# A change to a kernel

A Trainium2 kernel in Tile for eight cores. Each change is traced through the code before it is run; then its result is given, and at the end why.

## The inputs

From the reference program:

~~~python
kernel_name = 'mk_adj_ffn_d2_adj_r2_697c00'
~~~

The reference program's inputs, by name, type and shape, before any split over the cores:

~~~text
x: bfloat16 [2048, 256]
adj: bfloat16 [2048, 2048]
L0_ffn_gate_w: bfloat16 [64, 256]
L0_ffn_w1: bfloat16 [64, 256, 128]
L0_ffn_w3: bfloat16 [64, 256, 128]
L0_ffn_w2: bfloat16 [64, 128, 256]
L0_ffn_sw1: bfloat16 [256, 256]
L0_ffn_sw3: bfloat16 [256, 256]
L0_ffn_sw2: bfloat16 [256, 256]
L1_gnn_W_sa: bfloat16 [256, 256]
L1_gnn_a_sa: bfloat16 [1, 512]
L1_gnn_W_gcnb: bfloat16 [256, 256]
L1_gnn_b_gcnb: bfloat16 [256]
L1_gnn_Wa: bfloat16 [1, 512]
L1_gnn_ba: bfloat16 [1]
L1_gnn_Wb: bfloat16 [1, 512]
L1_gnn_bb: bfloat16 [1]
L1_ffn_Wg: bfloat16 [256, 8]
L1_ffn_W1: bfloat16 [8, 256, 256]
L1_ffn_b1: bfloat16 [8, 256]
L1_ffn_W2: bfloat16 [8, 256, 256]
L1_ffn_b2: bfloat16 [8, 256]
L1_ffn_gamma: bfloat16 [8, 256]
L1_ffn_beta: bfloat16 [8, 256]
~~~

## The kernel

This version passes the check below.

~~~python
import numpy as np
import concourse.bass as bass
import concourse.tile as tile
from concourse import mybir
BF = mybir.dt.bfloat16
F32 = mybir.dt.float32
FH = mybir.dt.float16
I32 = mybir.dt.int32
ALU = mybir.AluOpType
ACTF = mybir.ActivationFunctionType
AX = mybir.AxisListType.X
G = [list(range(8))]
CORES = ("core_a", "core_b", "hbm")
C = 24
CL = 12
NP = 96
CAP = 512
SYNC = mybir.DependencyInfo(mybir.DependencyClass.Sync, mybir.DependencyReason.DATA)
def input_shard_spec():
    return {"x": (CORES, None), "adj": (CORES, None)}
def kernel(tc, ins, outs):
    nc = tc.nc
    out = outs[0]
    V, S, T, P, SY = nc.vector, nc.scalar, nc.tensor, nc.gpsimd, nc.sync
    with (
        tc.sbuf_pool(name="w", bufs=1) as wp,
        tc.sbuf_pool(name="sb", bufs=1) as sb,
        tc.sbuf_pool(name="rot", bufs=3) as rot,
        tc.psum_pool(name="ps", bufs=8) as ps,
        tc.manual_schedule(),
    ):
        def bank(dtype=F32):
            return ps.tile([128, 512] if dtype == F32 else [128, 1024], dtype, name="bank")
        ev1 = [sb.tile([128, 8, 258], FH, name=f"ev1{t}") for t in range(2)]
        cnta = sb.tile([128, 8, 64], BF, name="cnta")
        xr = sb.tile([128, 8, 2, 8, C], FH, name="xr")
        yr = [sb.tile([128, 2, 4, 256], BF, name=f"yr{h}") for h in range(2)]
        ev3f = [sb.tile([128, 8, 130], F32, name=f"ev3_{t}") for t in range(2)]
        ev4 = [sb.tile([128, 8, 256], BF, name=f"ev4_{t}") for t in range(2)]
        pid = nc.sync.partition_id()
        x0 = sb.tile([128, 2, 256], BF, name="x0")
        adjn = sb.tile([128, 2, 2048], BF, name="adjn")
        adr = ins["adj"][:, :].rearrange("(t p) j -> p t j", p=128)
        SY.dma_start(out=x0[:], in_=ins["x"][:, :].rearrange("(t p) d -> p t d", p=128))
        for q in range(4):
            (SY if q % 2 else S).dma_start(out=adjn[:, :, q * 512:(q + 1) * 512], in_=adr[:, :, q * 512:(q + 1) * 512])
        cc_ctx = tc.collective(
            replica_groups=G,
            shared_outs=[ev1[0][:], ev1[1][:], cnta[:], xr[:], yr[0][0:NP], yr[1][0:NP], ev3f[0][:], ev3f[1][:], ev4[0][:], ev4[1][:]],
            sems=10,
        )
        cc = cc_ctx.__enter__()
        def gather(i, dst, src):
            inc = cc.remote_dma_broadcast_einops(dst, src, remote_sem=cc.sems[i], repeat="R p f -> S p R f")
            cc.wait_inc(cc.sems[i], inc, acquire=[dst])
        def alltoall(i, dst, src, pattern):
            inc = cc.remote_dma_broadcast_einops(dst, src, remote_sem=cc.sems[i], rearrange=pattern)
            cc.wait_inc(cc.sems[i], inc, acquire=[dst])
        identf = wp.tile([128, 128], F32, name="identf")
        P.memset(identf[:], 0.0)
        P.affine_select(out=identf[:], in_=identf[:], pattern=[[-1, 128]], compare_op=ALU.not_equal, fill=1.0, base=0, channel_multiplier=1)
        ident = wp.tile([128, 128], BF, name="ident")
        V.tensor_copy(out=ident[:], in_=identf[:])
        identh = wp.tile([128, 128], FH, name="identh")
        V.tensor_copy(out=identh[:], in_=identf[:])
        ones = wp.tile([128, 128], BF, name="ones")
        V.memset(ones[:], 1.0)
        iotaW = wp.tile([128, 512], BF, name="iotaW")
        V.memset(iotaW[:], 1.0)
        nhalf = wp.tile([128, 16], F32, name="nhalf")
        V.memset(nhalf[:], -0.5)
        mine1 = [sb.tile([128, 258], FH, name=f"mine1{t}") for t in range(2)]
        for tt in range(2):
            V.memset(mine1[tt][:, 256:258], 1.0)
        warm = wp.tile([128, 4], F32, name="warm")
        S.activation(out=warm[:, 0:1], in_=nhalf[:, 0:1], func=ACTF.Exp)
        def keep_warm(n):
            pt = bank()
            for _ in range(n):
                T.matmul(pt[:], lhsT=ident[:], rhs=iotaW[:], start=True, stop=True)
        def stats(src, name):
            st = rot.tile([128, 6], F32, name="bnst")
            mv = sb.tile([128, 2], F32, name=name + "mv")
            ve = sb.tile([128, 1], F32, name=name + "ve")
            rstd = sb.tile([128, 1], F32, name=name + "rs")
            V.bn_stats(out=st[:], in_=src)
            V.bn_aggr(out=mv[:], in_=st[:])
            V.tensor_scalar(out=ve[:], in0=mv[:, 1:2], scalar1=1e-5, scalar2=None, op0=ALU.add)
            P.tensor_tensor(out=rstd[:], in0=ve[:], in1=nhalf[:, 0:1], op=ALU.pow)
            return mv, rstd
        def normalize(dst, src, ms):
            V.tensor_scalar(out=dst, in0=src, scalar1=ms[0][:, 0:1], scalar2=ms[1][:], op0=ALU.subtract, op1=ALU.mult)
        ms = [stats(x0[:, tt, :], f"l0{tt}") for tt in range(2)]
        for tt in range(2):
            normalize(mine1[tt][:, 0:256], x0[:, tt, :], ms[tt])
            gather([0, 9][tt], ev1[tt][:], mine1[tt][:])
        sent1 = wp.tile([128, 1], F32, name="sent1")
        gate1 = P.memset(sent1[:], 0.0)
        upper = wp.tile([128, 128], BF, name="upper")
        P.affine_select(out=upper[:], in_=ones[:], pattern=[[1, 128]], compare_op=ALU.is_gt, fill=0.0, base=0, channel_multiplier=-1)
        iotaC = wp.tile([128, C, 8], BF, name="iotaC")
        P.iota(iotaC[:], pattern=[[1, C], [0, 8]], base=1, channel_multiplier=0, allow_small_or_imprecise_dtypes=True)
        first = []
        def load(name, shape, view, t=None):
            t = wp.tile(shape, BF, name=name) if t is None else t
            d = SY.dma_start(out=t[:] if not isinstance(t, bass.AP) else t, in_=view)
            if not first:
                tc.add_manual_dep(d.ins, gate1.ins.name, SYNC, reason="behind the first gather")
                first.append(d)
            return t
        kp = "(k p) n -> p k n"
        gw = load("gw", [64, 256], ins["L0_ffn_gate_w"][:, :])
        rows = wp.tile([24, 128], BF, name="rows")
        load("", None, ins["L1_ffn_b1"][:, :].rearrange("e (k h) -> (e k) h", h=128), rows[0:16, :])
        load("", None, ins["L1_gnn_Wa"][:, :].rearrange("o (k h) -> (o k) h", h=128), rows[16:20, :])
        load("", None, ins["L1_gnn_Wb"][:, :].rearrange("o (k h) -> (o k) h", h=128), rows[20:24, :])
        wsa = load("wsa", [128, 2, 256], ins["L1_gnn_W_sa"][:, :].rearrange(kp, p=128))
        abc = load("abc", [128, 512], ins["L1_gnn_a_sa"][:, :].broadcast_to([128, 512]))
        tri = nc.inline_tensor(np.tril(np.ones((8, 8), np.float32), -1), name="tri")
        prev = wp.tile([128, 8], F32, name="prev")
        SY.dma_start(out=prev[:], in_=tri[bass.ds(pid, 1), :].broadcast_to([128, 8]))
        fw2 = load("fw2", [128, 8, 2, 256], ins["L1_ffn_W2"][:, :, :].rearrange("e (k p) h -> p e k h", p=128))
        sw1 = load("sw1", [128, 2, 256], ins["L0_ffn_sw1"][:, :].rearrange("(p k) n -> p k n", k=2))
        sw3 = load("sw3", [128, 2, 256], ins["L0_ffn_sw3"][:, :].rearrange("(p k) n -> p k n", k=2))
        w1 = load("w1", [128, 8, 2, 128], ins["L0_ffn_w1"][bass.ds(pid * 8, 8), :, :].rearrange("e (p k) h -> p e k h", k=2))
        w3 = load("w3", [128, 8, 2, 128], ins["L0_ffn_w3"][bass.ds(pid * 8, 8), :, :].rearrange("e (p k) h -> p e k h", k=2))
        w2 = load("w2", [128, 8, 256], ins["L0_ffn_w2"][bass.ds(pid * 8, 8), :, :].rearrange("e p d -> p e d"))
        sw2 = load("sw2", [128, 2, 256], ins["L0_ffn_sw2"][:, :].rearrange(kp, p=128))
        wg = wp.tile([128, 2, 258], BF, name="wg")
        load("", None, ins["L1_gnn_W_gcnb"][:, :].rearrange(kp, p=128), wg[:, :, 0:256])
        brow = wp.tile([1, 258], BF, name="brow")
        load("", None, ins["L1_gnn_b_gcnb"][:].unsqueeze(0), brow[:, 0:256])
        load("", None, ins["L1_gnn_ba"][:].unsqueeze(0), brow[:, 256:257])
        load("", None, ins["L1_gnn_bb"][:].unsqueeze(0), brow[:, 257:258])
        fwg = load("fwg", [128, 2, 8], ins["L1_ffn_Wg"][:, :].rearrange(kp, p=128))
        fb2 = load("fb2", [8, 256], ins["L1_ffn_b2"][:, :])
        fbeta = load("fbeta", [8, 256], ins["L1_ffn_beta"][:, :])
        fw1 = load("fw1", [128, 8, 2, 256], ins["L1_ffn_W1"][:, :, :].rearrange("e (k p) h -> p e k h", p=128))
        fgam = load("fgam", [128, 8, 256], ins["L1_ffn_gamma"][:, :].unsqueeze(0).broadcast_to([128, 8, 256]))
        adjT = sb.tile([128, 16, 256], BF, name="adjT")
        maskP = sb.tile([128, 16, 256], BF, name="maskP", tag="mN")
        for q in range(4):
            pt = bank(BF)
            for kk in range(4):
                for tt in range(2):
                    k = q * 4 + kk
                    T.transpose(pt[:, kk * 256 + tt * 128: kk * 256 + tt * 128 + 128], adjn[:, tt, k * 128:(k + 1) * 128], ident[:])
            S.copy(out=adjT[:, q * 4:(q + 1) * 4, :].rearrange("p k i -> p (k i)"), in_=pt[:])
            V.tensor_single_scalar(out=maskP[:, q * 4:(q + 1) * 4, :], in_=adjT[:, q * 4:(q + 1) * 4, :], scalar=0.0, op=ALU.is_gt)
        junk = [sb.tile([128, 2048], BF, name=f"junk{t}", tag=f"he{t}") for t in range(2)]
        cnt = sb.tile([128, 2], F32, name="cnt")
        asum = sb.tile([128, 2], F32, name="asum")
        rsq = sb.tile([128, 2], F32, name="rsq")
        rdeg = sb.tile([128, 2], F32, name="rdeg")
        arat = sb.tile([128, 2], F32, name="arat")
        for tt in range(2):
            V.tensor_scalar(out=junk[0][:], in0=adjn[:, tt, :], scalar1=0.0, scalar2=0.0, op0=ALU.is_gt, op1=ALU.add, accum_out=cnt[:, tt:tt + 1])
            S.activation(out=junk[1][:], in_=adjn[:, tt, :], func=ACTF.Identity, accum_out=asum[:, tt:tt + 1])
        V.tensor_scalar(out=cnt[:], in0=cnt[:], scalar1=1e-24, scalar2=None, op0=ALU.max)
        P.tensor_tensor(out=rsq[:], in0=cnt[:], in1=nhalf[:, 0:2], op=ALU.pow)
        V.tensor_tensor(out=rdeg[:], in0=cnt[:], in1=rsq[:], op=ALU.mult)
        V.tensor_tensor(out=rdeg[:], in0=rdeg[:], in1=asum[:], op=ALU.add)
        V.reciprocal(out=rdeg[:], in_=rdeg[:])
        V.tensor_tensor(out=arat[:], in0=rdeg[:], in1=rsq[:], op=ALU.mult)
        pa = [bank() for _ in range(2)]
        pm = [bank() for _ in range(2)]
        def mix(t, tt):
            for r in range(8):
                k = 2 * r + t
                for pb, w in ((pa, adjT), (pm, maskP)):
                    T.matmul(pb[tt][:, 0:256], lhsT=w[:, k, tt * 128:(tt + 1) * 128], rhs=ev1[t][:, r, 0:256], start=(t == 0 and r == 0), stop=(t == 1 and r == 7))
        for t in range(2):
            for tt in range(2):
                mix(t, tt)
        gsu = wp.tile([64, 1], F32, name="gsu")
        gwc = wp.tile([64, 256], FH, name="gwc")
        S.activation(out=gwc[:], in_=gw[:], func=ACTF.Identity, scale=1.0 / 256, accum_out=gsu[:])
        V.tensor_scalar(out=gwc[:], in0=gw[:], scalar1=gsu[:], scalar2=None, op0=ALU.subtract)
        gwT = wp.tile([128, 2, 64], FH, name="gwT")
        pt = bank(FH)
        for k in range(2):
            T.transpose(pt[:, k * 64:(k + 1) * 64], gwc[:, k * 128:(k + 1) * 128], identh[0:64, 0:64])
        S.copy(out=gwT[:].rearrange("p k e -> p (k e)"), in_=pt[:, 0:128])
        ws = wp.tile([128, 8, 2], F32, name="ws")
        def mean_w2(e):
            for k in range(2):
                jk = rot.tile([128, 256], BF, name="jk", bufs=1)
                S.activation(out=jk[:], in_=fw2[:, e, k, :], func=ACTF.Identity, scale=1.0 / 256, accum_out=ws[:, e, k:k + 1])
        def centre(e, eng=None):
            for k in range(2):
                (eng or V).tensor_scalar(out=fw2[:, e, k, :], in0=fw2[:, e, k, :], scalar1=ws[:, e, k:k + 1], scalar2=1.0, op0=ALU.subtract, op1=ALU.mult)
        rT = wp.tile([128, 24], BF, name="rT")
        pt = bank(BF)
        T.transpose(pt[:, 0:24], rows[:], ident[0:24, 0:24])
        V.tensor_copy(out=rT[:], in_=pt[:, 0:24])
        vf = wp.tile([128, 2, 2], F32, name="vf")
        for k in range(2):
            for j in range(2):
                jv = rot.tile([128, 256], F32, name="rf", bufs=4)
                V.tensor_tensor(out=jv[:], in0=wsa[:, k, :], in1=abc[:, j * 256:(j + 1) * 256], op=ALU.mult)
                V.tensor_reduce(out=vf[:, k, j:j + 1], in_=jv[:], axis=AX, op=ALU.add)
        vh = wp.tile([128, 2, 4], BF, name="vh")
        vl = wp.tile([128, 2, 4], BF, name="vl")
        V.tensor_copy(out=vh[:, :, 0:2], in_=vf[:])
        V.tensor_copy(out=vh[:, :, 2], in_=rT[:, 18:20])
        V.tensor_copy(out=vh[:, :, 3], in_=rT[:, 22:24])
        V.memset(vl[:], 0.0)
        V.tensor_tensor(out=vl[:, :, 0:2], in0=vf[:], in1=vh[:, :, 0:2], op=ALU.subtract)
        vbh = wp.tile([128, 2, 128], BF, name="vbh")
        vbl = wp.tile([128, 2, 128], BF, name="vbl")
        V.tensor_copy(out=vbh[:], in_=vh[:, :, 0:1].broadcast_to([128, 2, 128]))
        V.tensor_copy(out=vbl[:], in_=vl[:, :, 0:1].broadcast_to([128, 2, 128]))
        for e in range(3):
            mean_w2(e)
        x1 = [sb.tile([128, 256], F32, name=f"x1{t}") for t in range(2)]
        x1h = [sb.tile([128, 256], FH, name=f"x1h{t}") for t in range(2)]
        xn1 = [sb.tile([128, 256], FH, name=f"xn1{t}") for t in range(2)]
        xR1 = sb.tile([128, 2, 256], FH, name="xR1")
        xT1 = sb.tile([128, 2, 256], FH, name="xT1")
        top = [sb.tile([128, 8], F32, name=f"top{t}") for t in range(2)]
        A = [sb.tile([128, 64], BF, name=f"A{t}") for t in range(2)]
        nrs = [sb.tile([128, 1], F32, name=f"nrs{t}") for t in range(2)]
        nmr = [sb.tile([128, 1], F32, name=f"nmr{t}") for t in range(2)]
        pl = [None, None]
        def lnT(src, dst, tt, xT, inter):
            pt = bank(FH)
            for k in range(2):
                T.transpose(pt[:, k * 128:(k + 1) * 128], dst[:, (slice(k, 256, 2) if inter else slice(k * 128, (k + 1) * 128))], identh[:])
            S.copy(out=xT[:, :, tt * 128:(tt + 1) * 128], in_=pt[:, 0:256].rearrange("p (k t) -> p k t", k=2))
        ms = [None, None]
        u1 = [rot.tile([128, 256], F32, name="rf", bufs=4) for _ in range(2)]
        for tt in range(2):
            V.scalar_tensor_tensor(out=u1[tt][:], in0=pm[tt][:, 0:256], scalar=arat[:, tt:tt + 1], in1=x0[:, tt, :], op0=ALU.mult, op1=ALU.add)
            V.scalar_tensor_tensor(out=x1h[tt][:], in0=pa[tt][:, 0:256], scalar=rdeg[:, tt:tt + 1], in1=u1[tt][:], op0=ALU.mult, op1=ALU.add)
            lnT(None, x1h[tt], tt, xR1, False)
            pl[tt] = bank()
            for k in range(2):
                T.matmul(pl[tt][:, 0:64], lhsT=xR1[:, k, tt * 128:(tt + 1) * 128], rhs=gwT[:, k, :], start=(k == 0), stop=(k == 1))
            ms[tt] = stats(x1h[tt][:], f"l1{tt}")
            P.tensor_scalar(out=nrs[tt][:], in0=ms[tt][1][:], scalar1=-1.0, scalar2=1.0, op0=ALU.mult, op1=ALU.mult)
            P.tensor_tensor(out=nmr[tt][:], in0=ms[tt][0][:, 0:1], in1=nrs[tt][:], op=ALU.mult)
            V.max(out=top[tt][:], in_=pl[tt][:, 0:64])
            V.tensor_scalar(out=A[tt][:], in0=pl[tt][:, 0:64], scalar1=top[tt][:, 1:2], scalar2=None, op0=ALU.is_ge)
            keep_warm(4)
        for tt in range(2):
            S.activation(out=xn1[tt][:], in_=x1h[tt][:], func=ACTF.Identity, scale=ms[tt][1][:], bias=nmr[tt][:])
        pp = bank()
        T.matmul(pp[:, 0:64], lhsT=upper[:], rhs=A[0][:], start=True, stop=True)
        T.matmul(pp[:, 64:128], lhsT=upper[:], rhs=A[1][:], start=True, stop=False)
        T.matmul(pp[:, 64:128], lhsT=ones[:], rhs=A[0][:], start=False, stop=True)
        T.matmul(pp[:, 128:192], lhsT=ones[:], rhs=A[0][:], start=True, stop=False)
        T.matmul(pp[:, 128:192], lhsT=ones[:], rhs=A[1][:], start=False, stop=True)
        posf = sb.tile([128, 2, 64], BF, name="posf")
        cntb = sb.tile([128, 64], BF, name="cntb")
        Pm = [sb.tile([128, 2, 8, CL, 8], BF, name=f"Pm{t}") for t in range(2)]
        for tt in range(2):
            V.scalar_tensor_tensor(out=posf[:, tt, :], in0=pp[:, tt * 64:(tt + 1) * 64], scalar=1.0, in1=A[tt][:], op0=ALU.add, op1=ALU.mult)
        S.copy(out=cntb[:], in_=pp[:, 128:192])
        gather(1, cnta[:], cntb[:])
        def onehot(dst, tt, ch, scale=None):
            pv = posf[:, tt, :].rearrange("p (s e) -> p s e", e=8).unsqueeze(2).broadcast_to([128, 8, CL, 8])
            V.tensor_tensor(out=dst, in0=iotaC[:, ch * CL:(ch + 1) * CL, :].unsqueeze(1).broadcast_to([128, 8, CL, 8]), in1=pv, op=ALU.is_equal)
        for ch in range(2):
            for tt in range(2):
                onehot(Pm[tt][:, ch], tt, ch)
        sg = sb.tile([128, 2, 64], F32, name="sg")
        for tt in range(2):
            S.activation(out=sg[:, tt, :], in_=pl[tt][:, 0:64], func=ACTF.Exp, scale=nrs[tt][:])
        xg = sb.tile([128, 8, 2, 8, C], FH, name="xg")
        keep_warm(3)
        for ch in range(2):
            for s4 in range(2):
                for kd in range(2):
                    pg = bank()
                    for tt in range(2):
                        T.matmul(pg[:, 0:384], lhsT=xn1[tt][:, kd:256:2], rhs=Pm[tt][:, ch, 4 * s4:4 * s4 + 4].rearrange("p s l e -> p (s l e)"), start=(tt == 0), stop=(tt == 1))
                    src = pg[:, 0:384].rearrange("p (s c e) -> p s e c", s=4, e=8)
                    (V.tensor_copy if ch == 1 and kd == 1 else S.copy)(out=xg[:, 4 * s4:4 * s4 + 4, kd, :, ch * CL:(ch + 1) * CL], in_=src)
                    if ch == 0 and kd == 1:
                        V.scalar_tensor_tensor(out=x1[s4][:], in0=pa[s4][:, 0:256], scalar=rdeg[:, s4:s4 + 1], in1=u1[s4][:], op0=ALU.mult, op1=ALU.add)
        alltoall(2, xr[:].rearrange("p r k e c -> p r (k e c)"), xg[:].rearrange("p r k e c -> p r (k e c)"), "R p S f -> S p R f")
        V.tensor_scalar(out=sg[:], in0=sg[:], scalar1=1.0, scalar2=None, op0=ALU.add)
        V.reciprocal(out=sg[:], in_=sg[:])
        ssum = sb.tile([128, 2], F32, name="ssum")
        for tt in range(2):
            V.tensor_tensor(out=sg[:, tt, :], in0=sg[:, tt, :], in1=A[tt][:], op=ALU.mult)
        V.tensor_reduce(out=ssum[:], in_=sg[:], axis=AX, op=ALU.add)
        V.tensor_scalar(out=ssum[:], in0=ssum[:], scalar1=1e-20, scalar2=0.4, op0=ALU.add, op1=ALU.mult)
        V.reciprocal(out=ssum[:], in_=ssum[:])
        mxf = sb.tile([128, 1], F32, name="mxf")
        V.tensor_reduce(out=mxf[:], in_=cntb[:], axis=AX, op=ALU.max)
        mxi = sb.tile([128, 1], I32, name="mxi")
        V.tensor_copy(out=mxi[:], in_=mxf[:])
        offm = sb.tile([128, 8, 64], BF, name="offm")
        P.tensor_tensor(out=offm[:], in0=cnta[:], in1=prev[:].unsqueeze(2).broadcast_to([128, 8, 64]), op=ALU.mult)
        off = sb.tile([128, 64], F32, name="off")
        V.tensor_reduce(out=off[:], in_=offm[:].rearrange("p r e -> p e r"), axis=AX, op=ALU.add)
        gpos = sb.tile([128, 2, 64], F32, name="gpos")
        V.tensor_tensor(out=gpos[:], in0=posf[:], in1=off[:].unsqueeze(1).broadcast_to([128, 2, 64]), op=ALU.add)
        Wt = sb.tile([128, 2, 64], BF, name="Wt")
        V.scalar_tensor_tensor(out=sg[:], in0=gpos[:], scalar=float(CAP), in1=sg[:], op0=ALU.is_le, op1=ALU.mult)
        V.tensor_tensor(out=Wt[:], in0=sg[:], in1=ssum[:].unsqueeze(2).broadcast_to([128, 2, 64]), op=ALU.mult)
        S.activation(out=warm[:, 1:2], in_=warm[:, 0:1], func=ACTF.Silu)
        for tt in range(2):
            lnT(None, xn1[tt], tt, xT1, True)
        gs = sb.tile([128, 2, 256], BF, name="gs")
        for h in range(2):
            p1 = bank()
            for k in range(2):
                T.matmul(p1[:, 0:256], lhsT=sw1[:, k, h * 128:(h + 1) * 128], rhs=xT1[:, k, :], start=(k == 0), stop=(k == 1))
            for k in range(2):
                T.matmul(p1[:, 256:512], lhsT=sw3[:, k, h * 128:(h + 1) * 128], rhs=xT1[:, k, :], start=(k == 0), stop=(k == 1))
            sl = rot.tile([128, 384], F32, name="sl")
            S.activation(out=sl[:, 0:256], in_=p1[:, 0:256], func=ACTF.Silu)
            V.tensor_tensor(out=gs[:, h, :], in0=sl[:, 0:256], in1=p1[:, 256:512], op=ALU.mult)
        Pw = [sb.tile([128, 2, 8, CL, 8], BF, name=f"Pw{t}") for t in range(2)]
        PwT = sb.tile([128, 2, 8, 256], BF, name="PwT")
        for h in range(2):
            P.memset(yr[h][NP:128], 0.0)
        P.memset(PwT[NP:128], 0.0)
        for ch in range(2):
            for tt in range(2):
                V.tensor_tensor(out=Pw[tt][:, ch], in0=Pm[tt][:, ch], in1=Wt[:, tt, :].rearrange("p (s e) -> p s e", e=8).unsqueeze(2).broadcast_to([128, 8, CL, 8]), op=ALU.mult)
        def pw_transposes(eq):
            for ch in range(2):
                pt = bank(BF)
                for e4 in range(4):
                    for tt in range(2):
                        T.transpose(pt[0:NP, e4 * 256 + tt * 128: e4 * 256 + tt * 128 + 128], Pw[tt][:, ch, :, :, eq * 4 + e4].rearrange("p s l -> p (s l)"), ident[:])
                dst = PwT[0:NP, ch, eq * 4:(eq + 1) * 4, :].rearrange("p e t -> p (e t)")
                if ch == 0:
                    S.copy(out=dst, in_=pt[0:NP, :])
                else:
                    V.tensor_copy(out=dst, in_=pt[0:NP, :])
        pw_transposes(0)
        ge = [sb.tile([128, 2, 2, NP], BF, name=f"ge{i}") for i in range(4)]
        ye = [sb.tile([NP, 2, 4, 256], BF, name=f"ye{h}") for h in range(2)]
        def up(e2):
            p1, p3 = bank(), bank()
            for i in range(2):
                e = e2 * 2 + i
                for w, pb in ((w1, p1), (w3, p3)):
                    for k in range(2):
                        T.matmul(pb[:, i * 192:(i + 1) * 192], lhsT=w[:, e, k, :], rhs=xr[:, :, k, e, :].rearrange("p r (c l) -> p c r l", l=CL), start=(k == 0), stop=(k == 1))
            sl = rot.tile([128, 384], F32, name="sl")
            S.activation(out=sl[:], in_=p1[:, 0:384], func=ACTF.Silu)
            V.tensor_tensor(out=ge[e2][:].rearrange("p e c m -> p (e c m)"), in0=sl[:], in1=p3[:, 0:384], op=ALU.mult)
        def down(e2):
            for ch in range(2):
                py = bank()
                for i in range(2):
                    T.matmul(py[0:NP, i * 256:(i + 1) * 256], lhsT=ge[e2][:, i, ch, :], rhs=w2[:, 2 * e2 + i, :], start=True, stop=True)
                dst = ye[e2 // 2][:, ch, 2 * (e2 % 2):2 * (e2 % 2) + 2, :].rearrange("p e d -> p (e d)")
                if ch == 0:
                    S.copy(out=dst, in_=py[0:NP, :])
                else:
                    V.tensor_copy(out=dst, in_=py[0:NP, :])
        def back(h):
            alltoall(3 + h, yr[h][0:NP].rearrange("p c e d -> p (c e d)"), ye[h][:].rearrange("p c e d -> p (c e d)"), "R (S a) f -> S (R a) f")
        up(0)
        up(1)
        down(0)
        up(2)
        down(1)
        back(0)
        up(3)
        down(2)
        down(3)
        back(1)
        S.activation(out=warm[:, 2:3], in_=warm[:, 0:1], func=ACTF.Exp)
        pw_transposes(1)
        maskN = sb.tile([128, 16, 256], BF, name="maskN", tag="mN")
        for q in range(4):
            V.tensor_single_scalar(out=maskN[:, q * 4:(q + 1) * 4, :], in_=adjT[:, q * 4:(q + 1) * 4, :], scalar=0.0, op=ALU.not_equal)
        for e in range(3, 8):
            mean_w2(e)
        b1f = wp.tile([128, 16], F32, name="b1f")
        V.tensor_copy(out=b1f[:], in_=rT[:, 0:16])
        V.tensor_copy(out=wg[:, :, 256], in_=rT[:, 16:18])
        V.tensor_copy(out=wg[:, :, 257], in_=rT[:, 20:22])
        V.tensor_scalar(out=wg[:], in0=wg[:], scalar1=16.0, scalar2=None, op0=ALU.mult)
        b2s = wp.tile([8, 1], F32, name="b2s")
        b2c = wp.tile([128, 256], BF, name="b2c")
        P.memset(b2c[:], 0.0)
        S.activation(out=b2c[0:8, :], in_=fb2[:], func=ACTF.Identity, scale=1.0 / 256, accum_out=b2s[:])
        P.tensor_scalar(out=b2c[0:8, :], in0=fb2[:], scalar1=b2s[:], scalar2=1.0, op0=ALU.subtract, op1=ALU.mult)
        sel = wp.tile([128, 8, 128], BF, name="sel")
        V.tensor_copy(out=sel[:], in_=ident[:, 0:8].unsqueeze(2).broadcast_to([128, 8, 128]))
        for e in range(4):
            centre(e)
        mx = nc.values_load(mxi[0:1, 0:1], min_val=0, max_val=256)
        with tc.If(mx > C):
            Wo = sb.tile([128, 64, 2], F32, name="Wo")
            V.scalar_tensor_tensor(out=Wo[:].rearrange("p e t -> p t e"), in0=posf[:], scalar=float(C), in1=Wt[:], op0=ALU.is_gt, op1=ALU.mult)
            with tc.For_i(0, 64) as e:
                l1 = sb.tile([128, 2, 128], BF, name="l1")
                l3 = sb.tile([128, 2, 128], BF, name="l3")
                l2 = sb.tile([128, 256], BF, name="l2")
                SY.dma_start(out=l1[:], in_=ins["L0_ffn_w1"][bass.ds(e, 1), :, :].rearrange("o (p k) h -> p (o k) h", k=2))
                SY.dma_start(out=l3[:], in_=ins["L0_ffn_w3"][bass.ds(e, 1), :, :].rearrange("o (p k) h -> p (o k) h", k=2))
                SY.dma_start(out=l2[:], in_=ins["L0_ffn_w2"][bass.ds(e, 1), :, :].rearrange("o p d -> p (o d)"))
                wo = sb.tile([128, 2], F32, name="wo")
                V.tensor_copy(out=wo[:], in_=Wo[:, bass.ds(e, 1), :].rearrange("p o t -> p (o t)"))
                ph = bank()
                for i, w in enumerate((l1, l3)):
                    for k in range(2):
                        T.matmul(ph[:, i * 256:(i + 1) * 256], lhsT=w[:, k, :], rhs=xT1[:, k, :], start=(k == 0), stop=(k == 1))
                so = sb.tile([128, 256], F32, name="so")
                S.activation(out=so[:], in_=ph[:, 0:256], func=ACTF.Silu)
                go = sb.tile([128, 256], BF, name="go")
                V.tensor_tensor(out=go[:], in0=so[:], in1=ph[:, 256:512], op=ALU.mult)
                pq = bank()
                for tt in range(2):
                    T.matmul(pq[:, tt * 256:(tt + 1) * 256], lhsT=go[:, tt * 128:(tt + 1) * 128], rhs=l2[:], start=True, stop=True)
                    V.scalar_tensor_tensor(out=x1[tt][:], in0=pq[:, tt * 256:(tt + 1) * 256], scalar=wo[:, tt:tt + 1], in1=x1[tt][:], op0=ALU.mult, op1=ALU.add)
        x2 = [sb.tile([128, 256], F32, name=f"x2{t}") for t in range(2)]
        mine3f = [sb.tile([128, 130], F32, name=f"mine3{t}") for t in range(2)]
        mine3 = [m[:].bitcast(FH) for m in mine3f]
        po = [bank() for _ in range(2)]
        for tt in range(2):
            ts = slice(tt * 128, (tt + 1) * 128)
            for h in range(2):
                T.matmul(po[tt][:, 0:256], lhsT=gs[:, h, ts], rhs=sw2[:, h, :], start=(h == 0), stop=False)
            for ch in range(2):
                for e in range(4):
                    T.matmul(po[tt][:, 0:256], lhsT=PwT[:, ch, e, ts], rhs=yr[0][:, ch, e, :], start=False, stop=False)
        ms = [None, None]
        for tt in range(2):
            ts = slice(tt * 128, (tt + 1) * 128)
            for ch in range(2):
                for e in range(4):
                    T.matmul(po[tt][:, 0:256], lhsT=PwT[:, ch, 4 + e, ts], rhs=yr[1][:, ch, e, :], start=False, stop=(ch == 1 and e == 3))
            V.tensor_tensor(out=x2[tt][:], in0=po[tt][:, 0:256], in1=x1[tt][:], op=ALU.add)
            ms[tt] = stats(x2[tt][:], f"l2{tt}")
        xT2 = sb.tile([128, 2, 256], FH, name="xT2")
        psc = bank()
        sc = [sb.tile([128, 4], F32, name=f"sc{t}") for t in range(2)]
        scc = [sb.tile([128, 2], F32, name=f"scc{t}") for t in range(2)]
        epsi = sb.tile([128, 2], F32, name="epsi")
        for tt in range(2):
            normalize(mine3[tt][:, 0:256], x2[tt][:], ms[tt])
            lnT(x2[tt], mine3[tt], tt, xT2, False)
            i = 0
            for k in range(2):
                for vv in (vh, vl):
                    T.matmul(psc[:, tt * 4:(tt + 1) * 4], lhsT=xT2[:, k, tt * 128:(tt + 1) * 128], rhs=vv[:, k, :], start=(i == 0), stop=(i == 3))
                    i += 1
            V.tensor_scalar(out=scc[tt][:], in0=psc[:, tt * 4:tt * 4 + 2], scalar1=80.0, scalar2=-80.0, op0=ALU.min, op1=ALU.max)
            S.activation(out=mine3f[tt][:, 128:129], in_=scc[tt][:, 1:2], func=ACTF.Exp, scale=-1.0)
            S.activation(out=mine3f[tt][:, 129:130], in_=scc[tt][:, 1:2], func=ACTF.Exp, scale=-0.01)
            gather(5 + tt, ev3f[tt][:], mine3f[tt][:])
        for tt in range(2):
            V.tensor_copy(out=sc[tt][:], in_=psc[:, tt * 4:(tt + 1) * 4])
        psl = bank()
        i = 0
        for k in range(2):
            for vv in (vbh, vbl):
                T.matmul(psl[:, 0:256], lhsT=vv[:, k, :], rhs=xT2[:, k, :], start=(i == 0), stop=(i == 3))
                i += 1
        slc = sb.tile([128, 256], F32, name="slc")
        V.tensor_scalar(out=slc[:], in0=psl[:, 0:256], scalar1=80.0, scalar2=-80.0, op0=ALU.min, op1=ALU.max)
        L99 = sb.tile([128, 256], BF, name="L99")
        S.activation(out=L99[:], in_=slc[:], func=ACTF.Exp, scale=-0.99)
        for tt in range(2):
            S.activation(out=epsi[:, tt:tt + 1], in_=scc[tt][:, 0:1], func=ACTF.Exp, scale=0.01)
        for e in range(4, 8):
            centre(e, P)
        x2h = [sb.tile([128, 256], F32, name=f"x2h{t}") for t in range(2)]
        for tt in range(2):
            P.tensor_scalar(out=x2h[tt][:], in0=x2[tt][:], scalar1=0.5, scalar2=1.0, op0=ALU.add, op1=ALU.mult)
        eT = [sb.tile([128, 8, 256], BF, name=f"eT{t}", tag=f"he{t}") for t in range(2)]
        adjTv = adjT[:].rearrange("p (r t) i -> p t r i", t=2)
        maskv = maskN[:].rearrange("p (r t) i -> p t r i", t=2)
        pT = [bank() for _ in range(2)]
        pE = [bank() for _ in range(2)]
        pS = bank()
        ev3 = [m[:].bitcast(FH) for m in ev3f]
        for t in range(2):
            for r in range(8):
                et = rot.tile([128, 256], BF, name="rb")
                V.tensor_scalar(out=et[:], in0=L99[:], scalar1=ev3f[t][:, r, 128:129], scalar2=ev3f[t][:, r, 129:130], op0=ALU.mult, op1=ALU.min)
                (P if r % 4 == 3 else V).tensor_tensor(out=eT[t][:, r, :], in0=et[:], in1=maskv[:, t, r, :], op=ALU.mult)
            for r in range(8):
                for kd in range(2):
                    T.matmul(pT[kd][:, 0:256], lhsT=ev3[t][:, r, kd * 128:(kd + 1) * 128], rhs=adjTv[:, t, r, :], start=(t == 0 and r == 0), stop=(t == 1 and r == 7))
        for t in range(2):
            for r in range(8):
                for kd in range(2):
                    T.matmul(pE[kd][:, 0:256], lhsT=ev3[t][:, r, kd * 128:(kd + 1) * 128], rhs=eT[t][:, r, :], start=(t == 0 and r == 0), stop=(t == 1 and r == 7))
        tsT = sb.tile([128, 2, 256], FH, name="tsT")
        exT = sb.tile([128, 2, 256], BF, name="exT")
        for kd in range(2):
            S.mul(out=tsT[:, kd, :], in_=pT[kd][:, 0:256], mul=1.0 / 16)
        for kd in range(2):
            (S.copy if kd else V.tensor_copy)(out=exT[:, kd, :], in_=pE[kd][:, 0:256])
        for tt in range(2):
            n = 0
            for t in range(2):
                for r in range(8):
                    T.matmul(pS[:, tt:tt + 1], lhsT=eT[t][:, r, tt * 128:(tt + 1) * 128], rhs=ones[:, 0:1], start=(n == 0), stop=(n == 15))
                    n += 1
        x3 = [sb.tile([128, 256], F32, name=f"x3{t}") for t in range(2)]
        at = [sb.tile([128, 2], F32, name=f"at{t}") for t in range(2)]
        ca = [sb.tile([128, 1], F32, name=f"ca{t}") for t in range(2)]
        es = [sb.tile([128, 1], F32, name=f"es{t}") for t in range(2)]
        pB = [bank() for _ in range(2)]
        pA = [bank() for _ in range(2)]
        t1 = [rot.tile([128, 256], F32, name="rf", bufs=4) for _ in range(2)]
        for tt in range(2):
            ts = slice(tt * 128, (tt + 1) * 128)
            T.matmul(pB[tt][:, 0:258], lhsT=ones[0:1, :], rhs=brow[:], start=True, stop=False)
            for kd in range(2):
                T.matmul(pB[tt][:, 0:258], lhsT=tsT[:, kd, ts], rhs=wg[:, kd, :], start=False, stop=(kd == 1))
            V.tensor_tensor(out=at[tt][:], in0=pB[tt][:, 256:258], in1=sc[tt][:, 2:4], op=ALU.add)
            S.activation(out=at[tt][:], in_=at[tt][:], func=ACTF.Tanh, scale=0.5)
            V.tensor_scalar(out=at[tt][:], in0=at[tt][:], scalar1=0.5, scalar2=0.5, op0=ALU.mult, op1=ALU.add)
            S.mul(out=t1[tt][:], in_=pB[tt][:, 0:256], mul=at[tt][:, 1:2])
        for tt in range(2):
            ts = slice(tt * 128, (tt + 1) * 128)
            for kd in range(2):
                T.matmul(pA[tt][:, 0:256], lhsT=exT[:, kd, ts], rhs=wsa[:, kd, :], start=(kd == 0), stop=(kd == 1))
            V.scalar_tensor_tensor(out=es[tt][:], in0=epsi[:, tt:tt + 1], scalar=1e-5, in1=pS[:, tt:tt + 1], op0=ALU.mult, op1=ALU.add)
            V.reciprocal(out=es[tt][:], in_=es[tt][:])
            V.tensor_tensor(out=ca[tt][:], in0=at[tt][:, 0:1], in1=es[tt][:], op=ALU.mult)
        xm = [sb.tile([128, 256], FH, name=f"xm{t}") for t in range(2)]
        xmT = sb.tile([128, 2, 256], FH, name="xmT")
        gate = [sb.tile([128, 8], F32, name=f"gate{t}") for t in range(2)]
        gb = [sb.tile([128, 8], BF, name=f"gb{t}") for t in range(2)]
        gateT = [sb.tile([8, 128], BF, name=f"gateT{t}") for t in range(2)]
        hT, py, po4 = {}, {}, [None, None]
        t2 = [rot.tile([128, 256], F32, name="rf", bufs=4) for _ in range(2)]
        for tt in range(2):
            V.scalar_tensor_tensor(out=t2[tt][:], in0=pA[tt][:, 0:256], scalar=ca[tt][:], in1=t1[tt][:], op0=ALU.mult, op1=ALU.add)
            S.activation(out=t2[tt][:], in_=t2[tt][:], func=ACTF.Tanh, scale=0.5)
        ms = [None, None]
        for tt in range(2):
            V.scalar_tensor_tensor(out=x3[tt][:], in0=t2[tt][:], scalar=0.5, in1=x2h[tt][:], op0=ALU.mult, op1=ALU.add)
            ms[tt] = stats(x3[tt][:], f"l3{tt}")
        for tt in range(2):
            normalize(xm[tt][:], x3[tt][:], ms[tt])
            lnT(x3[tt], xm[tt], tt, xmT, False)
        def router(tt):
            ts = slice(tt * 128, (tt + 1) * 128)
            pr = bank()
            for k in range(2):
                T.matmul(pr[:, 0:8], lhsT=xmT[:, k, ts], rhs=fwg[:, k, :], start=(k == 0), stop=(k == 1))
            rt = sb.tile([128, 8], F32, name=f"rt{tt}")
            gm = sb.tile([128, 8], F32, name=f"gm{tt}")
            g4 = sb.tile([128, 8], F32, name=f"g4{tt}")
            gsum = sb.tile([128, 1], F32, name=f"gsum{tt}")
            V.max(out=rt[:], in_=pr[:, 0:8])
            V.tensor_scalar(out=gm[:], in0=pr[:, 0:8], scalar1=rt[:, 1:2], scalar2=None, op0=ALU.is_ge)
            V.tensor_scalar(out=g4[:], in0=pr[:, 0:8], scalar1=rt[:, 0:1], scalar2=None, op0=ALU.subtract)
            S.activation(out=g4[:], in_=g4[:], func=ACTF.Exp)
            V.tensor_tensor(out=g4[:], in0=g4[:], in1=gm[:], op=ALU.mult)
            V.tensor_reduce(out=gsum[:], in_=g4[:], axis=AX, op=ALU.add)
            V.reciprocal(out=gsum[:], in_=gsum[:])
            V.tensor_scalar(out=gate[tt][:], in0=g4[:], scalar1=gsum[:], scalar2=None, op0=ALU.mult)
            V.tensor_scalar(out=gb[tt][:], in0=g4[:], scalar1=gsum[:], scalar2=None, op0=ALU.mult)
        def beta(tt):
            pt = bank(BF)
            T.transpose(pt[0:8, 0:128], gb[tt][:], ident[:])
            S.copy(out=gateT[tt][:], in_=pt[0:8, 0:128])
        def hidden(tt, e):
            ts = slice(tt * 128, (tt + 1) * 128)
            ph = bank()
            h = hT[tt, e] = rot.tile([128, 2, 128], BF, name="hT")
            for j in range(2):
                for k in range(2):
                    T.matmul(ph[:, j * 128:(j + 1) * 128], lhsT=fw1[:, e, k, j * 128:(j + 1) * 128], rhs=xmT[:, k, ts], start=(k == 0), stop=(k == 1))
            S.activation(out=h[:, 0, :], in_=ph[:, 0:128], func=ACTF.Relu, bias=b1f[:, 2 * e:2 * e + 1])
            V.tensor_scalar(out=h[:, 1, :], in0=ph[:, 128:256], scalar1=b1f[:, 2 * e + 1:2 * e + 2], scalar2=0.0, op0=ALU.add, op1=ALU.max)
        rs4 = {}
        def project(tt, e):
            p = py[tt, e] = bank()
            for j in range(2):
                T.matmul(p[:, 0:256], lhsT=hT[tt, e][:, j, :], rhs=fw2[:, e, j, :], start=(j == 0), stop=False)
            T.matmul(p[:, 0:256], lhsT=sel[:, e, :], rhs=b2c[:], start=False, stop=True)
            vs = rot.tile([128, 1], F32, name="vs")
            sq = rot.tile([128, 256], BF, name="rb")
            S.activation(out=sq[:], in_=p[:, 0:256], func=ACTF.Square, scale=1.0 / 16, accum_out=vs[:])
            r = rs4[tt, e] = rot.tile([128, 1], F32, name="rs4")
            P.tensor_scalar(out=vs[:], in0=vs[:], scalar1=1e-5, scalar2=1.0, op0=ALU.add, op1=ALU.mult)
            P.tensor_tensor(out=r[:], in0=vs[:], in1=nhalf[:, 0:1], op=ALU.pow)
            P.tensor_tensor(out=r[:], in0=r[:], in1=gate[tt][:, e:e + 1], op=ALU.mult)
        zs = {}
        def scale(tt, e):
            z = zs[tt, e] = rot.tile([128, 256], BF, name="z")
            V.scalar_tensor_tensor(out=z[:], in0=py[tt, e][:, 0:256], scalar=rs4[tt, e][:], in1=fgam[:, e, :], op0=ALU.mult, op1=ALU.mult)
        def accumulate(tt, e):
            if e == 0:
                po4[tt] = bank()
            if e == 7:
                T.matmul(po4[tt][:, 0:256], lhsT=gateT[tt][:], rhs=fbeta[:], start=False, stop=False)
            T.matmul(po4[tt][:, 0:256], lhsT=ident[:], rhs=zs[tt, e][:], start=(e == 0), stop=(e == 7))
        def finish(tt):
            m4 = sb.tile([128, 256], BF, name=f"mine4{tt}")
            V.tensor_tensor(out=m4[:], in0=po4[tt][:, 0:256], in1=x3[tt][:], op=ALU.add)
            gather(7 + tt, ev4[tt][:], m4[:])
            SY.dma_start(out=out[:, :].rearrange("(r t p) f -> t p r f", r=8, p=128)[tt], in_=ev4[tt][:])
        seq = [(tt, e) for tt in range(2) for e in range(8)]
        for i in range(len(seq) + 4):
            if i < len(seq):
                if seq[i][1] == 0:
                    router(seq[i][0])
                hidden(*seq[i])
            if 0 <= i - 1 < len(seq):
                project(*seq[i - 1])
            if 0 <= i - 3 < len(seq):
                scale(*seq[i - 3])
                if seq[i - 3][1] == 1:
                    beta(seq[i - 3][0])
            if 0 <= i - 4 < len(seq):
                accumulate(*seq[i - 4])
                if seq[i - 4][1] == 7:
                    finish(seq[i - 4][0])
        cc_ctx.__exit__(None, None, None)
~~~

## The check

Each version is built for the chip and then run in the instruction-level simulator with its race detector on. The run must end, and the outputs must be finite and agree with the reference within bounds. A version can fail by a data race, a semaphore race, a deadlock, NaN or inf, wrong values, a read of memory that it has not written, or a refusal by the build. The simulator fills memory that was never written with NaN and refuses most reads of bytes that still belong to an earlier tile. Tile gives a tile its slot at its first write; tiles of one tag take their slots in the order in which the code first writes them, while other ready work may be reordered; a deadlock over slots is found when the kernel is built.

## Change 1, to the kernel above

~~~diff
--- before.py
+++ after.py
@@ -100,6 +100,10 @@
         P.affine_select(out=upper[:], in_=ones[:], pattern=[[1, 128]], compare_op=ALU.is_gt, fill=0.0, base=0, channel_multiplier=-1)
         iotaC = wp.tile([128, C, 8], BF, name="iotaC")
         P.iota(iotaC[:], pattern=[[1, C], [0, 8]], base=1, channel_multiplier=0, allow_small_or_imprecise_dtypes=True)
+        PwT = sb.tile([128, 2, 8, 256], BF, name="PwT")
+        for h in range(2):
+            P.memset(yr[h][NP:128], 0.0)
+        P.memset(PwT[NP:128], 0.0)
         first = []
         def load(name, shape, view, t=None):
             t = wp.tile(shape, BF, name=name) if t is None else t
@@ -169,9 +173,8 @@
                 k = 2 * r + t
                 for pb, w in ((pa, adjT), (pm, maskP)):
                     T.matmul(pb[tt][:, 0:256], lhsT=w[:, k, tt * 128:(tt + 1) * 128], rhs=ev1[t][:, r, 0:256], start=(t == 0 and r == 0), stop=(t == 1 and r == 7))
-        for t in range(2):
-            for tt in range(2):
-                mix(t, tt)
+        for tt in range(2):
+            mix(0, tt)
         gsu = wp.tile([64, 1], F32, name="gsu")
         gwc = wp.tile([64, 256], FH, name="gwc")
         S.activation(out=gwc[:], in_=gw[:], func=ACTF.Identity, scale=1.0 / 256, accum_out=gsu[:])
@@ -181,23 +184,25 @@
         for k in range(2):
             T.transpose(pt[:, k * 64:(k + 1) * 64], gwc[:, k * 128:(k + 1) * 128], identh[0:64, 0:64])
         S.copy(out=gwT[:].rearrange("p k e -> p (k e)"), in_=pt[:, 0:128])
-        ws = wp.tile([128, 8, 2], F32, name="ws")
-        def mean_w2(e):
-            for k in range(2):
-                jk = rot.tile([128, 256], BF, name="jk", bufs=1)
-                S.activation(out=jk[:], in_=fw2[:, e, k, :], func=ACTF.Identity, scale=1.0 / 256, accum_out=ws[:, e, k:k + 1])
-        def centre(e, eng=None):
-            for k in range(2):
-                (eng or V).tensor_scalar(out=fw2[:, e, k, :], in0=fw2[:, e, k, :], scalar1=ws[:, e, k:k + 1], scalar2=1.0, op0=ALU.subtract, op1=ALU.mult)
         rT = wp.tile([128, 24], BF, name="rT")
         pt = bank(BF)
         T.transpose(pt[:, 0:24], rows[:], ident[0:24, 0:24])
         V.tensor_copy(out=rT[:], in_=pt[:, 0:24])
+        for tt in range(2):
+            mix(1, tt)
+        ws = wp.tile([128, 8, 2], F32, name="ws")
+        def mean_w2(e):
+            for k in range(2):
+                jk = rot.tile([128, 256], BF, name="jk", bufs=1)
+                S.activation(out=jk[:], in_=fw2[:, e, k, :], func=ACTF.Identity, scale=1.0 / 256, accum_out=ws[:, e, k:k + 1])
+        def centre(e, eng=None):
+            for k in range(2):
+                (eng or V).tensor_scalar(out=fw2[:, e, k, :], in0=fw2[:, e, k, :], scalar1=ws[:, e, k:k + 1], scalar2=1.0, op0=ALU.subtract, op1=ALU.mult)
         vf = wp.tile([128, 2, 2], F32, name="vf")
         for k in range(2):
             for j in range(2):
                 jv = rot.tile([128, 256], F32, name="rf", bufs=4)
-                V.tensor_tensor(out=jv[:], in0=wsa[:, k, :], in1=abc[:, j * 256:(j + 1) * 256], op=ALU.mult)
+                P.tensor_tensor(out=jv[:], in0=wsa[:, k, :], in1=abc[:, j * 256:(j + 1) * 256], op=ALU.mult)
                 V.tensor_reduce(out=vf[:, k, j:j + 1], in_=jv[:], axis=AX, op=ALU.add)
         vh = wp.tile([128, 2, 4], BF, name="vh")
         vl = wp.tile([128, 2, 4], BF, name="vl")
@@ -242,6 +247,7 @@
             V.max(out=top[tt][:], in_=pl[tt][:, 0:64])
             V.tensor_scalar(out=A[tt][:], in0=pl[tt][:, 0:64], scalar1=top[tt][:, 1:2], scalar2=None, op0=ALU.is_ge)
             keep_warm(4)
+        centre(0, P)
         for tt in range(2):
             S.activation(out=xn1[tt][:], in_=x1h[tt][:], func=ACTF.Identity, scale=ms[tt][1][:], bias=nmr[tt][:])
         pp = bank()
@@ -303,6 +309,8 @@
         S.activation(out=warm[:, 1:2], in_=warm[:, 0:1], func=ACTF.Silu)
         for tt in range(2):
             lnT(None, xn1[tt], tt, xT1, True)
+        for e in range(1, 4):
+            centre(e, P)
         gs = sb.tile([128, 2, 256], BF, name="gs")
         for h in range(2):
             p1 = bank()
@@ -313,11 +321,9 @@
             sl = rot.tile([128, 384], F32, name="sl")
             S.activation(out=sl[:, 0:256], in_=p1[:, 0:256], func=ACTF.Silu)
             V.tensor_tensor(out=gs[:, h, :], in0=sl[:, 0:256], in1=p1[:, 256:512], op=ALU.mult)
+        for e in range(3, 5):
+            mean_w2(e)
         Pw = [sb.tile([128, 2, 8, CL, 8], BF, name=f"Pw{t}") for t in range(2)]
-        PwT = sb.tile([128, 2, 8, 256], BF, name="PwT")
-        for h in range(2):
-            P.memset(yr[h][NP:128], 0.0)
-        P.memset(PwT[NP:128], 0.0)
         for ch in range(2):
             for tt in range(2):
                 V.tensor_tensor(out=Pw[tt][:, ch], in0=Pm[tt][:, ch], in1=Wt[:, tt, :].rearrange("p (s e) -> p s e", e=8).unsqueeze(2).broadcast_to([128, 8, CL, 8]), op=ALU.mult)
@@ -332,7 +338,6 @@
                     S.copy(out=dst, in_=pt[0:NP, :])
                 else:
                     V.tensor_copy(out=dst, in_=pt[0:NP, :])
-        pw_transposes(0)
         ge = [sb.tile([128, 2, 2, NP], BF, name=f"ge{i}") for i in range(4)]
         ye = [sb.tile([NP, 2, 4, 256], BF, name=f"ye{h}") for h in range(2)]
         def up(e2):
@@ -367,12 +372,14 @@
         down(2)
         down(3)
         back(1)
+        centre(4, P)
         S.activation(out=warm[:, 2:3], in_=warm[:, 0:1], func=ACTF.Exp)
+        pw_transposes(0)
         pw_transposes(1)
         maskN = sb.tile([128, 16, 256], BF, name="maskN", tag="mN")
         for q in range(4):
             V.tensor_single_scalar(out=maskN[:, q * 4:(q + 1) * 4, :], in_=adjT[:, q * 4:(q + 1) * 4, :], scalar=0.0, op=ALU.not_equal)
-        for e in range(3, 8):
+        for e in range(5, 8):
             mean_w2(e)
         b1f = wp.tile([128, 16], F32, name="b1f")
         V.tensor_copy(out=b1f[:], in_=rT[:, 0:16])
@@ -386,8 +393,6 @@
         P.tensor_scalar(out=b2c[0:8, :], in0=fb2[:], scalar1=b2s[:], scalar2=1.0, op0=ALU.subtract, op1=ALU.mult)
         sel = wp.tile([128, 8, 128], BF, name="sel")
         V.tensor_copy(out=sel[:], in_=ident[:, 0:8].unsqueeze(2).broadcast_to([128, 8, 128]))
-        for e in range(4):
-            centre(e)
         mx = nc.values_load(mxi[0:1, 0:1], min_val=0, max_val=256)
         with tc.If(mx > C):
             Wo = sb.tile([128, 64, 2], F32, name="Wo")
@@ -463,7 +468,7 @@
         S.activation(out=L99[:], in_=slc[:], func=ACTF.Exp, scale=-0.99)
         for tt in range(2):
             S.activation(out=epsi[:, tt:tt + 1], in_=scc[tt][:, 0:1], func=ACTF.Exp, scale=0.01)
-        for e in range(4, 8):
+        for e in range(5, 8):
             centre(e, P)
         x2h = [sb.tile([128, 256], F32, name=f"x2h{t}") for t in range(2)]
         for tt in range(2):
@@ -479,7 +484,7 @@
             for r in range(8):
                 et = rot.tile([128, 256], BF, name="rb")
                 V.tensor_scalar(out=et[:], in0=L99[:], scalar1=ev3f[t][:, r, 128:129], scalar2=ev3f[t][:, r, 129:130], op0=ALU.mult, op1=ALU.min)
-                (P if r % 4 == 3 else V).tensor_tensor(out=eT[t][:, r, :], in0=et[:], in1=maskv[:, t, r, :], op=ALU.mult)
+                V.tensor_tensor(out=eT[t][:, r, :], in0=et[:], in1=maskv[:, t, r, :], op=ALU.mult)
             for r in range(8):
                 for kd in range(2):
                     T.matmul(pT[kd][:, 0:256], lhsT=ev3[t][:, r, kd * 128:(kd + 1) * 128], rhs=adjTv[:, t, r, :], start=(t == 0 and r == 0), stop=(t == 1 and r == 7))
@@ -600,9 +605,9 @@
             SY.dma_start(out=out[:, :].rearrange("(r t p) f -> t p r f", r=8, p=128)[tt], in_=ev4[tt][:])
         seq = [(tt, e) for tt in range(2) for e in range(8)]
         for i in range(len(seq) + 4):
+            if i in (1, 2):
+                router(i - 1)
             if i < len(seq):
-                if seq[i][1] == 0:
-                    router(seq[i][0])
                 hidden(*seq[i])
             if 0 <= i - 1 < len(seq):
                 project(*seq[i - 1])
~~~

### Trace

1. Hunks, in order.
- h1: `PwT` and three `P.memset` calls (`yr[h][NP:128]`, `PwT[NP:128]`) move up behind `iotaC`. They touch partitions 96-127 on the Pool queue.
- h2: the mix loop keeps only `mix(0, tt)`.
- h3: the `rT` transpose moves before `mix(1, tt)`. The `ws`, `mean_w2` and `centre` definitions move below it. The `jv` product goes from V to P.
- h4: `centre(0, P)` is added after the x1 loop.
- h5: `centre(1..3, P)` is added after the `xT1` transposes.
- h6: `mean_w2(3)` and `mean_w2(4)` are added after the `gs` loop, and the old `PwT` block is removed.
- h7, h8: `pw_transposes(0)` moves behind `back(1)`. `centre(4, P)` is added there, and the later `mean_w2` range becomes 5..7.
- h9, h10: `centre(0..3)` on V is removed, and the later range becomes `centre(5..7, P)`.
- h11: every `eT` product runs on V.
- h12: `router(0)` is called at i=1 and `router(1)` at i=2.

2. h1. Do the early memsets meet the remote writes? The shared outputs are `yr[0][0:NP]` and `yr[1][0:NP]`, partitions 0-95. The memsets cover 96-127, so the bytes are disjoint. `PwT` is an `sb` tile with a tag of its own; its rows 0-95 are still written by `pw_transposes`, and rows 96-127 by the memset before any `lhsT=PwT[...]` read. Pool may write SBUF. No loss here.

3. h2 and h3, banks. First writes on tag `bank` run `pa[0]`, `pm[0]`, `pa[1]`, `pm[1]`, then the `gwT` pt, then the `rT` pt. That is at most 6 of 8, and both pts are drained by `S.copy` and `V.tensor_copy`. Could the interleaved transposes clear an open group's bits? The Trainium skill's PSUM page confines that clearing to the bank holding the output, and these are different banks. In `mix(1, tt)`, start is false and stop comes at r=7, so each group still runs 16 matmuls from `mix(0)`'s r=0. `rows` and `gw` are loaded before their transposes, and their loads wait on `gate1`, which precedes everything here. The groups finish intact.

4. h3, the product on P. `wsa` and `abc` are SBUF bf16 and `jv` is SBUF fp32; no PSUM operand reaches Pool. V's reduce then reads `jv` across engines, a dependency that Tile tracks. `rf` has 4 buffers and four `jv` tiles, each released by its reduce. `u1` then takes freed slots. Legal.

5. h3 to h6, the `ws` columns. Who writes each before `centre` reads it? The writer is `accum_out=ws[:, e, k:k + 1]` in `mean_w2(e)`, and the reader is `scalar1=ws[:, e, k:k + 1]` in `centre(e)`. In code order:
- `for e in range(3): mean_w2(e)`, which the diff leaves in place after `vbl`, writes e=0,1,2, thus 6 of the 16 columns.
- `centre(0, P)`: column e=0 is written. Closed.
- `for e in range(1, 4): centre(e, P)`: trips are e=1 (written), e=2 (written) and e=3. For e=3, only `mean_w2(3)` could write `ws[:, 3, 0:1]` and `ws[:, 3, 1:2]`.
- `for e in range(3, 5): mean_w2(e)` stands after the `gs` loop, hence after the `centre` loop in code.

6. Could the scheduler put `mean_w2(3)` ahead of `centre(3, P)`? In code order `centre(3)` writes `fw2[:, 3, k, :]` and reads `ws[:, 3, k]`, while `mean_w2(3)` reads that `fw2` and writes that `ws`. Tile's tracking of reads after writes and writes after reads therefore places `mean_w2(3)` after `centre(3)` in both directions. No schedule cures it. Is there another writer of `ws`? There is no memset of it anywhere; its only writer is the `accum_out`. Pool reads two columns that nothing has written.

7. What do those bytes hold? `ws` is `wp.tile([128, 8, 2], F32, name="ws")` with its own tag in a pool of `bufs=1`. No earlier tile is known to have owned that slot, so the simulator's fill there is NaN. Were that read let through, the subtraction would turn all of `fw2[:, 3, :, :]` into NaN. The first event is the read itself, at `centre(3, P)`.

8. `centre(4, P)`, h7: `mean_w2(4)` comes earlier, in h6, so its column is written. `centre(5..7, P)` follows `mean_w2(5..7)`. Every e from 0 to 7 is centred once, so only e=3 is out of order. `jk` with `bufs=1` is written and released by S alone.

9. h7, `pw_transposes(0)`: `Pw` is written before it, and `PwT` experts 0-3 are read only in the `po` loop later. Its pt is a single bank each time, drained by S or V. It moves off the path before `up(0)` without removing a wait that `up` needs.

10. h11: both inputs and `eT` are SBUF bf16 on V; `et` (`rb`, 3 buffers) is read by the next V instruction. Fine.

11. h12: `router(0)` at i=1 precedes `project(0, 0)`, which reads `gate[0]`. `router(1)` at i=2 is well before `project(1, 0)` at i=9. `beta(0)` at i=4 reads `gb[0]`, already written, and `beta(1)` at i=12 reads `gb[1]`. Banks at i=2: one `ph`, up to two `py`, one `pr`, and no `po4` before i=4; that fits in 8. `xmT` is complete for both tiles before the loop.

12. Weighing. One fault is certain on every schedule: `centre(3, P)` is placed before `mean_w2(3)`, so `ws[:, 3, 0:2]` is read unwritten. The forecast is that the run stops on, or is charged with, a read of memory never written, with NaN as the nearest alternative label.

Verdict before the run: it reads memory that it has not written, or goes out of bounds (chance of passing: 3 in 100).

### Result

The version read memory that it had not written, or went out of bounds.

~~~text
concourse.bass_interp.WorkerFailure: Worker process crashed during simulation: 3 (exit code 1), 4 (exit code 1), 5 (exit code 1), 8 (exit code 1)
Worker 3 raised RuntimeError: Attempt to read data for sbuf tensor ws_369 (id: 71) accessed memory that's uninitialized
(The other workers' errors are in this exception's `raised`, and on stderr.)
~~~

## Trying a fix

Step 5 found it: the message's uninitialized `ws_369` is `ws`, read by `centre(3, P)` before `mean_w2(3)`. The repair must reverse that pair; moving `centre(3, P)` beside `centre(4, P)` does so without adding reductions ahead of the `gs` work. No other index is out of order.

~~~diff
--- before.py
+++ after.py
@@ -310,5 +310,5 @@
         for tt in range(2):
             lnT(None, xn1[tt], tt, xT1, True)
-        for e in range(1, 4):
+        for e in range(1, 3):
             centre(e, P)
         gs = sb.tile([128, 2, 256], BF, name="gs")
@@ -373,5 +373,6 @@
         down(3)
         back(1)
-        centre(4, P)
+        for e in range(3, 5):
+            centre(e, P)
         S.activation(out=warm[:, 2:3], in_=warm[:, 0:1], func=ACTF.Exp)
         pw_transposes(0)
~~~

Both `ws` columns of experts 3 and 4 are written after the `gs` loop, before their centring behind `back(1)`. Each expert is still averaged once and centred once, ahead of `project`. The patch adds no tile, bank or semaphore, only one more Pool pair at that place. The remaining risk is a fault that the early stop hid, in the moved mixes, the Pool products or the router order; the counts there leave room. Chance of passing: 91 in 100.

The patched version passed the check.

The run confirms that both means now stand before `centre(3, P)` and that no other fault fails this check; the patched version was not run on a chip. The patch cures the fault, because expert 3 is now centred by its true mean. It gives up the early place of that one centring, and keeps it on Pool. Directly behind the loop that calls `mean_w2(3)` and `mean_w2(4)` would also do. No run tested the other hunks one by one.

## Why change 1 failed

The deciding rule comes from the check: a version can fail by a read of memory that it has not written. In the original kernel the V loop `for e in range(4): centre(e)` came after `for e in range(3, 8): mean_w2(e)`, and that order protected the read. By the code, a chip would subtract whatever the two columns held, so expert 3's weights would be wrong (not run).

The trace in hindsight. Step 5 decided it by listing which `mean_w2(e)` precedes each `centre(e, P)`; step 6 ruled out a rescue by the scheduler.

Step 3 has one false statement and one loose one. "First writes on tag `bank` run `pa[0]`, `pm[0]`" omits the four `adjT` transpose tiles, one per q, which come first; the mix tiles are fifth to eighth, and those four are drained by copies. "their loads wait on `gate1`" holds explicitly for `gw` only: `if not first` gives the manual dependency to the first load alone, and the `rows` loads wait only by following it on the sync queue. Step 8 also places `centre(4, P)` in h7; h7 only removes the old `pw_transposes(0)` call, and `centre(4, P)` is added in h8. None of these touches the verdict.

The result settles step 7's doubt about the slot: the columns were uninitialized. Its NaN path was not run. The patched version passed with the regrouped mixes, the Pool products and the moved router calls in place, which agrees with steps 3, 4 and 11 on those hunks.

To carry over. When a change splits or moves loops that compute a per-index value and loops that consume it, list for each index which writer stands before its reader, especially at the ends of the new ranges.
